# A change to a kernel

A Trainium2 kernel in Tile. Each change is traced through the code before it is run; then its result is given, and at the end why.

## The inputs

The reference program's inputs, by name, type and shape:

~~~text
x: float32 [16, 512, 512]
ctx_768: float32 [16, 120, 384]
g_xattn: float32 [1]
g_ffn: float32 [1]
L0_xattn_Wq: float32 [512, 512]
L0_xattn_bq: float32 [512]
L0_xattn_Wk: float32 [384, 512]
L0_xattn_bk: float32 [512]
L0_xattn_Wv: float32 [384, 512]
L0_xattn_bv: float32 [512]
L0_xattn_Wo: float32 [512, 512]
L0_xattn_bo: float32 [512]
L0_ffn_weight_q: int8 [512, 512]
L0_ffn_weight_scale: float32 [512]
L0_ffn_bias: float32 [512]
~~~

## The kernel

This version passes the check below. Lines that stand in the diff are not repeated here, as marked.

~~~python
from contextlib import ExitStack
import concourse.bass as bass
import concourse.tile as tile
from concourse import mybir, bass_isa
from concourse.masks import make_identity
from concourse._compat import with_exitstack
FP = mybir.dt.float32
HP = mybir.dt.float16
I8 = mybir.dt.int8
I32 = mybir.dt.int32
AF = mybir.ActivationFunctionType
ALU = mybir.AluOpType
AX = mybir.AxisListType
PSUM = bass.MemoryType.PSUM
B, S, D, DC, KV = 16, 512, 512, 384, 120
NS = S // 128
NJ = 4
NG = 4
# ... lines 19 to 24 stand in the diff
def flamingo(ctx, tc, x, y, g_x, g_f, Wq, bq, Wk, bk, Wv, bv, Wo, bo, w8, wsc, fb, out):
# ... lines 26 to 36 stand in the diff
    ps_s = ctx.enter_context(tc.tile_pool(name="ps_s", bufs=1, space=PSUM))
    ps_o = ctx.enter_context(tc.tile_pool(name="ps_o", bufs=1, space=PSUM))
    ps_g = ctx.enter_context(tc.tile_pool(name="ps_g", bufs=4, space=PSUM))
    x_v = x.rearrange("b (p s) d -> b p s d", s=NS)
    o_v = out.rearrange("b (p s) d -> b p s d", s=NS)
    xt = {}
    def load_x(b):
        xt[b] = xp.tile([128, NS, D], FP, tag="x", name=f"x{b}")
        sp.dma_start(out=xt[b], in_=x_v[b])
    load_x(0)
    wf_q = [pp.tile([128, 2, D], FP, tag="P", name=f"wfq{i}") for i in range(2)]
    for i in range(2):
        act.dma_start(out=wf_q[i], in_=Wq[256 * i : 256 * i + 256, :].rearrange("(c p) n -> p c n", p=128))
    bias3 = cp.tile([128, 3, NJ], FP)
    for i, v in enumerate((bq, bk, bv)):
        act.dma_start(out=bias3[:, i, :], in_=v.rearrange("(j p) -> p j", p=128))
    gates = cp.tile([128, 2], FP)
    act.dma_start(out=gates[:, 0:1], in_=g_x.partition_broadcast(128))
    act.dma_start(out=gates[:, 1:2], in_=g_f.partition_broadcast(128))
    tg = cp.tile([128, 2], FP)
    act.activation(tg, gates, AF.Tanh)
    mhalf = cp.tile([128, NS], FP)
    pool.memset(mhalf, -0.5)
    magic = cp.tile([128, 1], FP)
    pool.memset(magic, MAGIC)
    ident = cp.tile([128, 128], HP)
    make_identity(nc, ident)
    sel = cp.tile([KV, NG, 32], FP)
    pool.memset(sel, 0.0)
# ... lines 66 to 76 stand in the diff
    part = cp.tile([128, 8], FP)
    def amax(dst, src, ax):
        dve.tensor_reduce(dst, src, ax, ALU.max, apply_absolute_value=True)
    for i in range(2):
        amax(part[:, i : i + 1], wf_q[i], AX.XY)
    dve.tensor_tensor(stat[:, 0:1], part[:, 0:1], part[:, 1:2], ALU.max)
    amax(stat[:, 1:2], bias3[:, 0, :], AX.X)
    pool.partition_all_reduce(sall[:, 0:2], stat[:, 0:2], 128, bass_isa.ReduceOp.max)
    def pow2(dst, src):
        dve.tensor_scalar(dst, src, 1e-12, None, ALU.max)
        dve.tensor_single_scalar(dst.bitcast(I32), dst.bitcast(I32), EXPMASK, ALU.bitwise_and)
    tq = cp.tile([128, 1], FP)
    dve.scalar_tensor_tensor(tq, sall[:, 1:2], 1.0 / 512, sall[:, 0:1], ALU.mult, ALU.add)
    p_q = cp.tile([128, 1], FP)
    pow2(p_q, tq)
    s_q = cp.tile([128, 1], FP)
    dve.reciprocal(s_q, p_q)
    dve.tensor_scalar(s_q, s_q, 8.0, None, ALU.mult)
    bq4 = cp.tile([128, NJ], FP)
    dve.tensor_scalar(bq4, bias3[:, 0, :], s_q, 4.0, ALU.mult, ALU.mult)
    w_q = cp.tile([128, 2, CQ, D], HP)
    w_k = cp.tile([128, 2, CK, D], HP)
    w_v = cp.tile([128, 2, CK, D], HP)
    w_o = cp.tile([128, 2, CQ, D], HP)
    def split(wt, c0, n, src, s):
        act.activation(wt[:, 0, c0 : c0 + n, :], src, AF.Copy, scale=s)
        dve.scalar_tensor_tensor(
            wt[:, 1, c0 : c0 + n, :], src, s, wt[:, 0, c0 : c0 + n, :], ALU.mult, ALU.subtract
        )
    for i in range(2):
        split(w_q, 2 * i, 2, wf_q[i], s_q)
    y_f = y.rearrange("b k d -> (b k d)").rearrange("(p f) -> p f", p=128)
    NYF = B * KV * DC // 128
    yp = cp.tile([128, 6], FP)
    for i in range(6):
        yt = qsp.tile([128, NYF // 6], FP, tag="qs", name=f"ys{i}")
        sp.dma_start(out=yt, in_=y_f[:, i * (NYF // 6) : (i + 1) * (NYF // 6)])
        amax(yp[:, i : i + 1], yt, AX.X)
    amax(stat[:, 7:8], yp, AX.X)
    def load_k(w, nm):
        ts = [pp.tile([128, 2, D], FP, tag="P", name=f"wf{nm}{i}") for i in range(2)]
        act.dma_start(out=ts[0], in_=w[0:256, :].rearrange("(c p) n -> p c n", p=128))
        act.dma_start(out=ts[1][:, 0:1, :], in_=w[256:384, :].rearrange("(c p) n -> p c n", p=128))
        return ts
    wf_k = load_k(Wk, "k")
    wf_v = load_k(Wv, "v")
    for i, ts in ((2, wf_k), (4, wf_v)):
        amax(part[:, i : i + 1], ts[0], AX.XY)
        amax(part[:, i + 1 : i + 2], ts[1][:, 0, :], AX.X)
        dve.tensor_tensor(stat[:, i : i + 1], part[:, i : i + 1], part[:, i + 1 : i + 2], ALU.max)
    amax(stat[:, 3:4], bias3[:, 1, :], AX.X)
    amax(stat[:, 5:6], bias3[:, 2, :], AX.X)
    wf_o = [hp.tile([128, 2, D], FP, tag=t, name=f"wfo{i}") for i, t in enumerate(("oh", "ol"))]
    for j in range(NJ):
        for i in range(2):
            act.dma_start(
                out=wf_o[i][32 * j : 32 * j + 32],
                in_=Wo[128 * j + 64 * i : 128 * j + 64 * i + 64, :].rearrange("(g d) n -> d g n", d=32),
            )
    for i in range(2):
        amax(part[:, i : i + 1], wf_o[i], AX.XY)
    dve.tensor_tensor(stat[:, 6:7], part[:, 0:1], part[:, 1:2], ALU.max)
    pool.partition_all_reduce(sall[:, 2:8], stat[:, 2:8], 128, bass_isa.ReduceOp.max)
    pv = cp.tile([128, 6], FP)
    dve.tensor_scalar(pv[:, 0:1], sall[:, 2:3], 1e-12, None, ALU.max)
    dve.tensor_scalar(pv[:, 1:2], sall[:, 4:5], 1e-12, None, ALU.max)
    dve.tensor_scalar(pv[:, 2:4], sall[:, 6:8], 1e-12, None, ALU.max)
    ay = cp.tile([128, 1], FP)
    dve.tensor_scalar(ay, sall[:, 7:8], float(DC), None, ALU.mult)
    dve.scalar_tensor_tensor(pv[:, 4:5], sall[:, 2:3], ay, sall[:, 3:4], ALU.mult, ALU.add)
    dve.scalar_tensor_tensor(pv[:, 5:6], sall[:, 4:5], ay, sall[:, 5:6], ALU.mult, ALU.add)
    pow2(pv, pv)
    iv = cp.tile([128, 6], FP)
    dve.reciprocal(iv, pv)
    s8 = cp.tile([128, 4], FP)
    dve.tensor_scalar(s8, iv[:, 0:4], 8.0, None, ALU.mult)
    s_y = s8[:, 3:4]
    py64 = cp.tile([128, 1], FP)
    dve.tensor_scalar(py64, pv[:, 3:4], 1.0 / 64, None, ALU.mult)
    s_k = cp.tile([128, 1], FP)
    dve.tensor_scalar(s_k, iv[:, 4:5], 2.0 ** 9, None, ALU.mult)
    c_k = cp.tile([128, 1], FP)
    dve.scalar_tensor_tensor(c_k, pv[:, 0:1], py64, s_k, ALU.mult, ALU.mult)
    c_v = cp.tile([128, 1], FP)
    dve.tensor_tensor(c_v, pv[:, 1:2], py64, ALU.mult)
    bks = cp.tile([128, NJ], FP)
    dve.tensor_scalar(bks, bias3[:, 1, :], s_k, None, ALU.mult)
    s_o = cp.tile([128, 1], FP)
    dve.tensor_scalar(s_o, iv[:, 5:6], 2.0 ** 13, None, ALU.mult)
    c_o = cp.tile([128, 1], FP)
    dve.scalar_tensor_tensor(c_o, pv[:, 5:6], 2.0 ** -16, pv[:, 2:3], ALU.mult, ALU.mult)
    dve.tensor_tensor(c_o, c_o, tg[:, 0:1], ALU.mult)
    e_s = cp.tile([128, 1], FP)
    dve.scalar_tensor_tensor(e_s, pv[:, 4:5], (32.0 ** -0.5) / (32.0 * 512.0), p_q, ALU.mult, ALU.mult)
    split(w_k, 0, 2, wf_k[0], s8[:, 0:1])
    split(w_k, 2, 1, wf_k[1][:, 0:1, :], s8[:, 0:1])
    split(w_v, 0, 2, wf_v[0], s8[:, 1:2])
    split(w_v, 2, 1, wf_v[1][:, 0:1, :], s8[:, 1:2])
    for i in range(2):
        split(w_o, 2 * i, 2, wf_o[i], s8[:, 2:3])
    bvb = cp.tile([KV, D], FP)
    act.dma_start(out=bvb, in_=bv.partition_broadcast(KV))
    bob = cp.tile([128, D], FP)
    act.dma_start(out=bob, in_=bo.partition_broadcast(128))
    wsg = cp.tile([128, D], FP)
    act.dma_start(out=wsg, in_=wsc.partition_broadcast(128))
    fbb = cp.tile([128, D], FP)
    act.dma_start(out=fbb, in_=fb.partition_broadcast(128))
    dve.tensor_scalar(bob, bob, tg[:, 0:1], None, ALU.mult)
    dve.tensor_scalar(wsg, wsg, tg[:, 1:2], None, ALU.mult)
    dve.tensor_scalar(fbb, fbb, tg[:, 1:2], None, ALU.mult)
    w8t = pp.tile([128, CQ * D // 4], I32, tag="P", name="w8t")
    act.dma_start(out=w8t.rearrange("p (c n) -> p c n", c=CQ), in_=w8.rearrange("(c p) n -> p c n", p=128))
    w8h = pp.tile([128, CQ * D], HP, tag="P", name="w8h")
    pool.tensor_copy(w8h, w8t.bitcast(I8))
# ... lines 192 to 268 stand in the diff
                for c in range(CK):
                    for (wi, yi) in ((0, 0), (0, 1), (1, 0)):
                        pe.matmul(
                            pk[:, j, :], w_k[:, wi, c, 128 * j : 128 * j + 128], yT[:, yi, c, 0:KV],
# ... lines 273 to 295 stand in the diff
                    pe.matmul(
# ... lines 297 to 515 stand in the diff
    "L0_ffn_weight_scale", "L0_ffn_bias",
]
def build(nc, args):
    with tile.TileContext(nc) as tc, tc.manual_schedule():
        flamingo(tc, *args)
def kernel(**inputs):
    import numpy as _np
    import concourse.bacc as _bacc
    from concourse.bass_utils import run_bass_kernel_spmd as _run
    nc = _bacc.Bacc("TRN2", target_bir_lowering=False, num_devices=1)
    arrays, args = {}, []
    for name in _INS:
        a = _np.ascontiguousarray(inputs[name])
        if a.dtype.itemsize == 1:
            a = a.view(_np.int32)
        arrays[f"in_{name}_dram"] = a
        args.append(
            nc.dram_tensor(f"in_{name}_dram", a.shape, mybir.dt.from_np(a.dtype), kind="ExternalInput").ap()
        )
    args.append(nc.dram_tensor("out_0_dram", (B, S, D), FP, kind="ExternalOutput").ap())
    build(nc, args)
    r = _run(nc, [arrays], core_ids=[0])
    return r.results[0]["out_0_dram"]
~~~

## The check

Each version is built for the chip and then run in the instruction-level simulator with its race detector on. The run must end, and the outputs must be finite and agree with the reference within bounds. A version can fail by a data race, a semaphore race, a deadlock, NaN or inf, wrong values, a read of memory that it has not written, or a refusal by the build. The simulator fills memory that was never written with NaN and refuses most reads of bytes that still belong to an earlier tile. Tile gives a tile its slot at its first write; tiles of one tag take their slots in the order in which the code first writes them, while other ready work may be reordered; a deadlock over slots is found when the kernel is built.

## Change 1, to the kernel above

~~~diff
--- before.py
+++ after.py
@@ -19,6 +19,10 @@
 CQ = D // 128
 CK = DC // 128
 MAGIC = 12582912.0
+PERIOD = 44.0
+XBUFS = 5
+QSBUFS = 5
+XQ_SHARED = True
 MSH = 2.0 ** -15
 EXPMASK = 0x7F800000
 @with_exitstack
@@ -26,11 +30,11 @@
     nc = tc.nc
     act, dve, pool, pe, sp = nc.scalar, nc.vector, nc.gpsimd, nc.tensor, nc.sync
     cp = ctx.enter_context(tc.tile_pool(name="const", bufs=1))
-    xp = ctx.enter_context(tc.tile_pool(name="xp", bufs=4))
+    xp = ctx.enter_context(tc.tile_pool(name="xp", bufs=XBUFS))
     fp = ctx.enter_context(tc.tile_pool(name="fp", bufs=2))
     ffp = ctx.enter_context(tc.tile_pool(name="ffp", bufs=4))
     hp = ctx.enter_context(tc.tile_pool(name="hp", bufs=1))
-    qsp = ctx.enter_context(tc.tile_pool(name="qsp", bufs=6))
+    qsp = ctx.enter_context(tc.tile_pool(name="qsp", bufs=QSBUFS))
     pp = ctx.enter_context(tc.tile_pool(name="pp", bufs=4))
     op = ctx.enter_context(tc.tile_pool(name="op", bufs=4))
     sm = ctx.enter_context(tc.tile_pool(name="sm", bufs=3))
@@ -66,11 +70,11 @@
     for g in range(NG):
         pool.memset(sel[:, g].rearrange("p (a b) -> p a b", b=NG)[:, :, g : g + 1], 1.0)
     ks = [cp.tile([97, NG, NJ, KV], HP, name=f"ks{i}") for i in range(2)]
-    kd = [cp.tile([128, NJ, NG, KV], HP, name=f"kd{i}") for i in range(2)]
+    kd = cp.tile([128, NJ, NG, KV], HP)
+    pool.memset(kd, 0.0)
     yhl = cp.tile([128, 2, DC], HP)
     for i in range(2):
         pool.memset(ks[i][96:97], -(2.0 ** 15))
-        pool.memset(kd[i], 0.0)
     pool.memset(yhl, 0.0)
     stat = cp.tile([128, 8], FP)
     sall = cp.tile([128, 8], FP)
@@ -192,77 +196,85 @@
     w_f = cp.tile([128, CQ * CQ, 128], HP)
     sp.dma_start_transpose(w_f, w8h)
     w_fv = w_f.rearrange("p (o i) n -> p i o n", i=CQ)
+    plan = []
+    def at(t, f, *args):
+        plan.append((t, len(plan), f, args))
     def rstd_of(mv, tagp):
-        ve = sm.tile([128, NS], FP, tag=tagp + "ve")
+        ve = sm.tile([128, NS], FP, tag=tagp + "ve", name="ve")
         pool.tensor_scalar(ve, mv[:, :, 1], 1e-5, None, ALU.add)
-        r0 = sm.tile([128, NS], FP, tag=tagp + "r0")
+        r0 = sm.tile([128, NS], FP, tag=tagp + "r0", name="r0")
         pool.tensor_tensor(r0, ve, mhalf, ALU.pow)
-        t = sm.tile([128, NS], FP, tag=tagp + "t")
+        t = sm.tile([128, NS], FP, tag=tagp + "t", name="t")
         pool.tensor_tensor(t, r0, r0, ALU.mult)
         pool.tensor_tensor(t, t, ve, ALU.mult)
         pool.tensor_scalar(t, t, -0.5, 1.5, ALU.mult, ALU.add)
         return r0, t
-    xT = {}
-    def stage_A(b):
-        st = sm.tile([128, NS, 6], FP, tag="st1", name="st1")
-        mv = sm.tile([128, NS, 2], FP, tag="mv1", name="mv1")
-        r4 = sm.tile([128, NS], FP, tag="r4", name="r4")
+    xT, V, QS, qhl, OT = {}, {}, {}, {}, {}
+    def plan_A(b, T):
         box = {}
-        items = []
         def stats(s):
-            def f():
-                dve.bn_stats(st[:, s, :], xt[b][:, s, :])
-                dve.bn_aggr(mv[:, s, :], st[:, s, :])
-            return f
-        def scal():
-            for k in ("xh", "xl"):
-                box[k] = hp.tile([128, NS, D], HP, tag=k, name=k)
-            r0, t = rstd_of(mv, "a")
-            dve.scalar_tensor_tensor(r4, r0, 4.0, t, ALU.mult, ALU.mult)
+            if s == 0:
+                box["st"] = sm.tile([128, NS, 6], FP, tag="st1", name="st1")
+                box["mv"] = sm.tile([128, NS, 2], FP, tag="mv1", name="mv1")
+            dve.bn_stats(box["st"][:, s, :], xt[b][:, s, :])
+            dve.bn_aggr(box["mv"][:, s, :], box["st"][:, s, :])
+        def scal1():
+            box["rt"] = rstd_of(box["mv"], "a")
+        def scal2():
+            box["r4"] = sm.tile([128, NS], FP, tag="r4", name="r4")
+            dve.scalar_tensor_tensor(box["r4"], box["rt"][0], 4.0, box["rt"][1], ALU.mult, ALU.mult)
         def norm(s):
-            def f():
-                xf = ffp.tile([128, D], FP, tag="f", name="xf")
-                dve.tensor_scalar(
-                    xf, xt[b][:, s, :], mv[:, s, 0:1], r4[:, s : s + 1], ALU.subtract, ALU.mult
-                )
-                xh, xl = box["xh"], box["xl"]
-                act.activation(xh[:, s, :], xf, AF.Copy)
-                pool.tensor_tensor(xl[:, s, :], xf, xh[:, s, :], ALU.subtract)
-                pool.tensor_tensor(xt[b][:, s, :], xt[b][:, s, :], bob, ALU.add)
-            return f
+            box["xf", s] = ffp.tile([128, D], FP, tag="f", name="xf")
+            dve.tensor_scalar(
+                box["xf", s], xt[b][:, s, :], box["mv"][:, s, 0:1], box["r4"][:, s : s + 1],
+                ALU.subtract, ALU.mult,
+            )
+        def high(s):
+            if s == 0:
+                box["xh"] = hp.tile([128, NS, D], HP, tag="xh", name="xh")
+            act.activation(box["xh"][:, s, :], box["xf", s], AF.Copy)
+        def low(s):
+            if s == 0:
+                box["xl"] = hp.tile([128, NS, D], HP, tag="xl", name="xl")
+            pool.tensor_tensor(box["xl"][:, s, :], box["xf", s], box["xh"][:, s, :], ALU.subtract)
+        def addb(s):
+            pool.tensor_tensor(xt[b][:, s, :], xt[b][:, s, :], bob, ALU.add)
+        def tr(i):
+            t = hp.tile([128, NS * CQ, 128], HP, tag=f"xT{i}", name=f"xT{i}")
+            sp.dma_start_transpose(t, box[("xh", "xl")[i]].rearrange("p s d -> p (s d)"))
+            xT[b, i] = t.rearrange("d (s c) p -> d c s p", c=CQ)
+        if b:
+            at(T - 66, load_x, b)
+        for s in range(NS):
+            at(T - 60 + s, stats, s)
+        at(T - 55.9, scal1)
+        at(T - 54.5, scal2)
+        for s in range(NS):
+            at(T - 54 + 2.5 * s, norm, s)
+            at(T - 53.4 + 2.5 * s, high, s)
+            at(T - 52.7 + 2.5 * s, low, s)
+            at(T - 22 + 3 * s, addb, s)
+        at(T - 44.5, tr, 0)
+        at(T - 43.5, tr, 1)
+    def plan_K(b, T):
+        i = b % 2
+        box = {}
+        def ld():
+            box["y"] = hp.tile([KV, DC], FP, tag="y", name="yt")
+            sp.dma_start(out=box["y"], in_=y[b])
+        def yhigh():
+            act.activation(yhl[0:KV, 0, :], box["y"], AF.Copy, scale=s_y[0:KV])
+        def ylow():
+            dve.scalar_tensor_tensor(
+                yhl[0:KV, 1, :], box["y"], s_y[0:KV], yhl[0:KV, 0, :], ALU.mult, ALU.subtract
+            )
         def tr():
-            t = [hp.tile([128, NS * CQ, 128], HP, tag=f"xT{i}", name=f"xT{i}") for i in range(2)]
-            sp.dma_start_transpose(t[0], box["xh"].rearrange("p s d -> p (s d)"))
-            sp.dma_start_transpose(t[1], box["xl"].rearrange("p s d -> p (s d)"))
-            xT[b] = [v.rearrange("d (s c) p -> d c s p", c=CQ) for v in t]
-        for s in range(NS):
-            items.append((b - 1.55 + 0.05 * s, stats(s)))
-        items.append((b - 1.36, scal))
-        for s in range(NS):
-            items.append((b - 1.34 + 0.08 * s, norm(s)))
-        items.append((b - 1.0, tr))
-        return items
-    V = {}
-    kst = {}
-    def stage_K(b):
-        i = b % 2
-        def ld():
-            yt = hp.tile([KV, DC], FP, tag="y", name="yt")
-            sp.dma_start(out=yt, in_=y[b])
-            kst["y", b] = yt
-        def sp_():
-            yt = kst["y", b]
-            act.activation(yhl[0:KV, 0, :], yt, AF.Copy, scale=s_y[0:KV])
-            dve.scalar_tensor_tensor(
-                yhl[0:KV, 1, :], yt, s_y[0:KV], yhl[0:KV, 0, :], ALU.mult, ALU.subtract
-            )
-            yT = hp.tile([128, 2, CK, 128], HP, tag="yT", name="yT")
+            box["yT"] = hp.tile([128, 2, CK, 128], HP, tag="yT", name="yT")
             sp.dma_start_transpose(
-                yT.rearrange("d h c p -> d (h c) p"), yhl.rearrange("p h d -> p (h d)")
-            )
-            kst["yT", b] = yT
+                box["yT"].rearrange("d h c p -> d (h c) p"), yhl.rearrange("p h d -> p (h d)")
+            )
         def kproj():
-            yT = kst["yT", b]
+            yT = box["yT"]
             pk = ps_g.tile([128, NJ, KV], FP, tag="g", name="pk")
             for j in range(NJ):
                 n = 0
@@ -273,23 +285,30 @@
                             start=n == 0, stop=n == 3 * CK - 1,
                         )
                         n += 1
-            kf = hp.tile([128, NJ, KV], FP, tag="kf", name="kf")
+            box["pk"] = pk
+        def kfull():
+            box["kf"] = hp.tile([128, NJ, KV], FP, tag="kf", name="kf")
             dve.scalar_tensor_tensor(
-                kf, pk, c_k, bks.unsqueeze(2).to_broadcast([128, NJ, KV]), ALU.mult, ALU.add
-            )
-            kh = hp.tile([128, NJ, KV], HP, tag="kh", name="kh")
-            act.activation(kh, kf, AF.Copy)
-            kl = hp.tile([128, NJ, KV], HP, tag="kl", name="kl")
-            pool.tensor_tensor(kl, kf, kh, ALU.subtract)
-            for g in range(NG):
-                r = slice(32 * g, 32 * g + 32)
-                sp.dma_start(out=kd[i][r, :, g, :], in_=kh[r])
-                sp.dma_start(out=ks[i][0:32, g], in_=kh[r])
-                sp.dma_start(out=ks[i][32:64, g], in_=kh[r])
-                sp.dma_start(out=ks[i][64:96, g], in_=kl[r])
+                box["kf"], box["pk"], c_k, bks.unsqueeze(2).to_broadcast([128, NJ, KV]),
+                ALU.mult, ALU.add,
+            )
+        def khigh():
+            box["kh"] = hp.tile([128, NJ, KV], HP, tag="kh", name="kh")
+            act.activation(box["kh"], box["kf"], AF.Copy)
+        def klow():
+            box["kl"] = hp.tile([128, NJ, KV], HP, tag="kl", name="kl")
+            pool.tensor_tensor(box["kl"], box["kf"], box["kh"], ALU.subtract)
+        def dkd(g):
+            r = slice(32 * g, 32 * g + 32)
+            sp.dma_start(out=kd[r, :, g, :], in_=box["kh"][r])
+        def dks(g):
+            r = slice(32 * g, 32 * g + 32)
+            sp.dma_start(out=ks[i][0:32, g], in_=box["kh"][r])
+            sp.dma_start(out=ks[i][32:64, g], in_=box["kh"][r])
+            sp.dma_start(out=ks[i][64:96, g], in_=box["kl"][r])
         def vproj():
-            yT = kst["yT", b]
-            pvv = ps_g.tile([KV, D], FP, tag="g", name="pvv")
+            yT = box["yT"]
+            box["pv"] = pvv = ps_g.tile([KV, D], FP, tag="g", name="pvv")
             n = 0
             for c in range(CK):
                 for (yi, wi) in ((0, 0), (0, 1), (1, 0)):
@@ -297,219 +316,231 @@
                         pvv, yT[:, yi, c, 0:KV], w_v[:, wi, c, :], start=n == 0, stop=n == 3 * CK - 1
                     )
                     n += 1
+        def vfull():
             V[b] = fp.tile([KV, D], FP, tag="V", name="V")
-            dve.scalar_tensor_tensor(V[b], pvv, c_v[0:KV], bvb, ALU.mult, ALU.add)
-        return [(b - 2.0, ld), (b - 1.5, sp_), (b - 1.05, kproj), (b - 0.3, vproj)]
-    QS = {}
-    qhl = {}
-    def stage_Q(b):
-        items = []
-        qh = fp.tile([128, NJ, S], HP, tag="qh", name="qh")
-        ql = hp.tile([128, NJ, S], HP, tag="xl", name="ql")
-        qhl[b] = qh
+            dve.scalar_tensor_tensor(V[b], box["pv"], c_v[0:KV], bvb, ALU.mult, ALU.add)
+        at(T - 72, ld)
+        at(T - 58, yhigh)
+        at(T - 57, ylow)
+        at(T - 56, tr)
+        at(T - 52, kproj)
+        at(T - 49.8, kfull)
+        at(T - 49, khigh)
+        at(T - 48.4, klow)
+        for g in range(NG):
+            at(T - 48.3 + 0.7 * g, dkd, g)
+            at(T - 42 + 2 * g, dks, g)
+        at(T - 14, vproj)
+        at(T - 11.5, vfull)
+    def plan_Q(b, T):
+        box = {}
         def proj(j):
-            def f():
-                pq = ps_g.tile([128, S], FP, tag="g", name="pq")
-                n = 0
-                for c in range(CQ):
-                    for (wi, xi) in ((0, 0), (0, 1), (1, 0)):
-                        pe.matmul(
-                            pq.rearrange("p (s t) -> p s t", t=128),
-                            w_q[:, wi, c, 128 * j : 128 * j + 128], xT[b][xi][:, c],
-                            start=n == 0, stop=n == 3 * CQ - 1,
-                        )
-                        n += 1
-                act.activation(qh[:, j, :], pq, AF.Identity, bias=bq4[:, j : j + 1])
-                dve.scalar_tensor_tensor(
-                    ql[:, j, :], pq, bq4[:, j : j + 1], qh[:, j, :], ALU.add, ALU.subtract
-                )
-            return f
-        def stack():
-            for g in range(NG):
-                t = qsp.tile([97, NJ, S], HP, tag="qs", name=f"qs{b}_{g}")
-                QS[b, g] = t
-                r = slice(32 * g, 32 * g + 32)
-                sp.dma_start(out=t[0:32], in_=qh[r])
-                sp.dma_start(out=t[32:64], in_=ql[r])
-                sp.dma_start(out=t[64:96], in_=qh[r])
+            box["p", j] = pq = ps_g.tile([128, S], FP, tag="g", name="pq")
+            n = 0
+            for c in range(CQ):
+                for (wi, xi) in ((0, 0), (0, 1), (1, 0)):
+                    pe.matmul(
+                        pq.rearrange("p (s t) -> p s t", t=128),
+                        w_q[:, wi, c, 128 * j : 128 * j + 128], xT[b, xi][:, c],
+                        start=n == 0, stop=n == 3 * CQ - 1,
+                    )
+                    n += 1
+        def high(j):
+            if j == 0:
+                qhl[b] = fp.tile([128, NJ, S], HP, tag="qh", name="qh")
+            act.activation(qhl[b][:, j, :], box["p", j], AF.Identity, bias=bq4[:, j : j + 1])
+        def low(j):
+            if j == 0:
+                box["ql"] = hp.tile([128, NJ, S], HP, tag="xl", name="ql")
+            dve.scalar_tensor_tensor(
+                box["ql"][:, j, :], box["p", j], bq4[:, j : j + 1], qhl[b][:, j, :],
+                ALU.add, ALU.subtract,
+            )
+        def stack(g):
+            t = qsp.tile([97, NJ, S], HP, tag="qs", name=f"qs{b}_{g}")
+            QS[b, g] = t
+            r = slice(32 * g, 32 * g + 32)
+            sp.dma_start(out=t[0:32], in_=qhl[b][r])
+            sp.dma_start(out=t[32:64], in_=box["ql"][r])
+            sp.dma_start(out=t[64:96], in_=qhl[b][r])
+        def mx(j, s):
+            box["m", j, s] = pm = ps_g.tile([128, NG, KV], FP, tag="g", name="pm")
+            pe.matmul(pm, qhl[b][:, j, 128 * s : 128 * s + 128], kd[:, j], start=True, stop=True)
+        def red(j, s):
+            if j == 0 and s == 0:
+                box["M"] = sm.tile([128, NS, NG, NJ], FP, tag="M", name="M")
+            dve.tensor_reduce(box["M"][:, s, :, j], box["m", j, s], AX.X, ALU.max)
+        def mh():
+            box["Mh"] = sm.tile([128, NS, NG * NJ], HP, tag="Mh", name="Mh")
+            dve.tensor_scalar(box["Mh"], box["M"].rearrange("p s g j -> p s (g j)"), MSH, None, ALU.mult)
+        def mt():
+            box["pmt"] = pmt = ps_g.tile([16, S], FP, tag="g", name="pmt")
+            for s in range(NS):
+                pe.matmul(pmt[:, 128 * s : 128 * s + 128], box["Mh"][:, s, :], ident, start=True, stop=True)
+        def me():
+            box["mT"] = hp.tile([16, S], HP, tag="mT", name="mT")
+            act.activation(box["mT"], box["pmt"], AF.Copy)
+        def row(g):
+            sp.dma_start(out=QS[b, g][96:97], in_=box["mT"][4 * g : 4 * g + 4, :])
         for j in range(NJ):
-            items.append((b - 0.9 + 0.14 * j, proj(j)))
-        items.append((b - 0.45, stack))
-        return items
-    def stage_C(b):
+            t = T - 40 + 6.5 * j
+            at(t, proj, j)
+            at(t + 2.8, high, j)
+            at(t + 3.5, low, j)
+            for s in range(NS):
+                at(t + 4 + 1.4 * s, mx, j, s)
+                at(t + 4.4 + 1.4 * s, red, j, s)
+        for g in range(NG):
+            at(T - 16.3 + 2 * g, stack, g)
+            at(T - 8.3 + 0.7 * g, row, g)
+        at(T - 11.4, mh)
+        at(T - 11.0, mt)
+        at(T - 10.5, me)
+    def plan_D(b, T):
         i = b % 2
-        items = []
-        M = sm.tile([128, NS, NG, NJ], FP, tag="M", name="M")
-        def mx(j, s):
-            def f():
-                pm = ps_g.tile([128, NG, KV], FP, tag="g", name="pm")
-                pe.matmul(
-                    pm, qhl[b][:, j, 128 * s : 128 * s + 128], kd[i][:, j], start=True, stop=True
-                )
-                dve.tensor_reduce(M[:, s, :, j], pm, AX.X, ALU.max)
-            return f
-        def row():
-            Mh = sm.tile([128, NS, NG * NJ], HP, tag="Mh", name="Mh")
-            dve.tensor_scalar(Mh, M.rearrange("p s g j -> p s (g j)"), MSH, None, ALU.mult)
-            pmt = ps_g.tile([16, S], FP, tag="g", name="pmt")
-            for s in range(NS):
-                pe.matmul(pmt[:, 128 * s : 128 * s + 128], Mh[:, s, :], ident, start=True, stop=True)
-            mT = hp.tile([16, S], HP, tag="mT", name="mT")
-            act.activation(mT, pmt, AF.Copy)
-            for g in range(NG):
-                sp.dma_start(out=QS[b, g][96:97], in_=mT[4 * g : 4 * g + 4, :])
-        for j in range(NJ):
-            for s in range(NS):
-                items.append((b - 0.7 + 0.14 * j + 0.03 * s, mx(j, s)))
-        items.append((b - 0.1, row))
-        return items
-    den = {}
-    Ou = {}
-    OT = {}
-    def stage_D(b):
-        i = b % 2
-        items = []
+        box = {}
         P = {}
         def sc(g, h):
-            def f():
-                pss = ps_s.tile([KV, 2, S], FP, tag="s", name="pss")
-                for k in range(2):
-                    j = 2 * h + k
-                    pe.matmul(pss[:, k, :], ks[i][:, g, j, :], QS[b, g][:, j, :], start=True, stop=True)
-                P[g, h] = pp.tile([KV, 2, S], FP, tag="P", name="P")
-                act.activation(P[g, h], pss, AF.Exp, scale=e_s[0:KV])
-            return f
+            box["s", g, h] = pss = ps_s.tile([KV, 2, S], FP, tag="s", name="pss")
+            for k in range(2):
+                j = 2 * h + k
+                pe.matmul(pss[:, k, :], ks[i][:, g, j, :], QS[b, g][:, j, :], start=True, stop=True)
+        def ex(g, h):
+            P[g, h] = pp.tile([KV, 2, S], FP, tag="P", name="P")
+            act.activation(P[g, h], box["s", g, h], AF.Exp, scale=e_s[0:KV])
         def av(g):
-            def f():
-                if g == 0:
-                    den[b] = ps_o.tile([128, S], FP, tag="den", name="den")
-                po = ps_o.tile([128, S], FP, tag="o", name="po")
-                for j in range(NJ):
-                    r = slice(32 * j, 32 * j + 32)
-                    pe.matmul(po[r], V[b][:, 128 * j + 32 * g : 128 * j + 32 * g + 32],
-                              P[g, j // 2][:, j % 2, :], start=True, stop=True,
-                              tile_position=(0, 32 * j))
-                for j in range(NJ):
-                    r = slice(32 * j, 32 * j + 32)
-                    pe.matmul(den[b][r], sel[:, g, :], P[g, j // 2][:, j % 2, :],
-                              start=g == 0, stop=g == NG - 1, tile_position=(0, 32 * j))
-                Ou[b, g] = op.tile([128, S], FP, tag="ou", name="ou")
-                act.activation(Ou[b, g], po, AF.Copy, scale=s_o)
-            return f
+            if g == 0:
+                box["den"] = ps_o.tile([128, S], FP, tag="den", name="den")
+            box["o"] = po = ps_o.tile([128, S], FP, tag="o", name="po")
+            for j in range(NJ):
+                r = slice(32 * j, 32 * j + 32)
+                pe.matmul(po[r], V[b][:, 128 * j + 32 * g : 128 * j + 32 * g + 32],
+                          P[g, j // 2][:, j % 2, :], start=True, stop=True, tile_position=(0, 32 * j))
+            for j in range(NJ):
+                r = slice(32 * j, 32 * j + 32)
+                pe.matmul(box["den"][r], sel[:, g, :], P[g, j // 2][:, j % 2, :],
+                          start=g == 0, stop=g == NG - 1, tile_position=(0, 32 * j))
+        def ev(g):
+            box["u", g] = op.tile([128, S], FP, tag="ou", name="ou")
+            act.activation(box["u", g], box["o"], AF.Copy, scale=s_o)
         def rec():
-            rc = hp.tile([128, S], FP, tag="rc", name="rc")
-            dve.reciprocal(rc, den[b])
-            Ou[b, "rc"] = rc
-            OT[b] = [hp.tile([128, NG, S], HP, tag=t, name=t) for t in ("oh", "ol")]
-        def fin(g):
-            def f():
-                R = ffp.tile([128, D], FP, tag="f", name="R")
-                dve.stream_shuffle(R, Ou[b, "rc"], [g] * 32)
-                o = Ou[b, g]
-                pool.tensor_tensor(o, o, R, ALU.mult)
-                act.activation(OT[b][0][:, g, :], o, AF.Copy)
-                pool.tensor_tensor(OT[b][1][:, g, :], o, OT[b][0][:, g, :], ALU.subtract)
-            return f
+            box["rc"] = hp.tile([128, S], FP, tag="rc", name="rc")
+            dve.reciprocal(box["rc"], box["den"])
+        def shuf(g):
+            box["R", g] = ffp.tile([128, D], FP, tag="f", name="R")
+            dve.stream_shuffle(box["R", g], box["rc"], [g] * 32)
+        def mul(g):
+            pool.tensor_tensor(box["u", g], box["u", g], box["R", g], ALU.mult)
+        def high(g):
+            if g == 0:
+                OT[b, 0] = hp.tile([128, NG, S], HP, tag="oh", name="oh")
+            act.activation(OT[b, 0][:, g, :], box["u", g], AF.Copy)
+        def low(g):
+            if g == 0:
+                OT[b, 1] = hp.tile([128, NG, S], HP, tag="ol", name="ol")
+            pool.tensor_tensor(OT[b, 1][:, g, :], box["u", g], OT[b, 0][:, g, :], ALU.subtract)
         for g in range(NG):
             for h in range(2):
-                items.append((b + 0.24 * g + 0.12 * h, sc(g, h)))
-            items.append((b + 0.24 * g + 0.25, av(g)))
-        items.append((b + 1.0, rec))
-        for g in range(NG):
-            items.append((b + 1.02 + 0.04 * g, fin(g)))
-        return items
-    def stage_W(b):
-        items = []
-        st = sm.tile([128, NS, 6], FP, tag="st2", name="st2")
-        mv = sm.tile([128, NS, 2], FP, tag="mv2", name="mv2")
-        am = sm.tile([128, NS], FP, tag="am", name="am")
-        nm = sm.tile([128, NS], FP, tag="nm", name="nm")
-        xs = sm.tile([128, NS], FP, tag="xs", name="xs")
-        qs = sm.tile([128, NS], FP, tag="qsc", name="qsc")
-        xc = hp.tile([128, NS, D], FP, tag="xc", name="xc")
+                t = T + 5.5 * (2 * g + h)
+                at(t, sc, g, h)
+                at(t + 0.6, ex, g, h)
+            at(T + 5.5 * (2 * g + 1) + 2.6, av, g)
+            at(T + 5.5 * (2 * g + 1) + 4.7, ev, g)
+            at(T + 46.8 + 2.0 * g, shuf, g)
+            at(T + 47.5 + 2.5 * g, mul, g)
+            at(T + 48.9 + 2.5 * g, high, g)
+            at(T + 50.1 + 2.5 * g, low, g)
+        at(T + 43.3, rec)
+    def plan_W(b, T):
         box = {}
         def wo(s):
-            def f():
-                pw = ps_g.tile([128, D], FP, tag="g", name="pw")
-                n = 0
-                for g in range(NG):
-                    for (oi, wi) in ((0, 0), (0, 1), (1, 0)):
-                        pe.matmul(pw, OT[b][oi][:, g, 128 * s : 128 * s + 128], w_o[:, wi, g, :],
-                                  start=n == 0, stop=n == 3 * NG - 1)
-                        n += 1
-                x1 = xt[b][:, s, :]
-                dve.scalar_tensor_tensor(x1, pw, c_o, x1, ALU.mult, ALU.add)
-                dve.bn_stats(st[:, s, :], x1)
-                dve.bn_aggr(mv[:, s, :], st[:, s, :])
-                pool.tensor_scalar(nm[:, s : s + 1], mv[:, s, 0:1], -1.0, None, ALU.mult)
-                act.activation(xc[:, s, :], x1, AF.Identity, bias=nm[:, s : s + 1])
-                amax(am[:, s : s + 1], xc[:, s, :], AX.X)
-                pool.tensor_tensor(x1, x1, fbb, ALU.add)
-            return f
-        def scal():
-            box["q"] = hp.tile([128, NS, D], HP, tag="xT0", name="xq")
-            r0, t = rstd_of(mv, "w")
-            r = sm.tile([128, NS], FP, tag="r2", name="r2")
-            pool.tensor_tensor(r, r0, t, ALU.mult)
+            box["w", s] = pw = ps_g.tile([128, D], FP, tag="g", name="pw")
+            n = 0
+            for g in range(NG):
+                for (oi, wi) in ((0, 0), (0, 1), (1, 0)):
+                    pe.matmul(pw, OT[b, oi][:, g, 128 * s : 128 * s + 128], w_o[:, wi, g, :],
+                              start=n == 0, stop=n == 3 * NG - 1)
+                    n += 1
+        def res(s):
+            x1 = xt[b][:, s, :]
+            dve.scalar_tensor_tensor(x1, box["w", s], c_o, x1, ALU.mult, ALU.add)
+            if s == 0:
+                for k, n in (("st", 6), ("mv", 2)):
+                    box[k] = sm.tile([128, NS, n], FP, tag=k + "2", name=k)
+                for k in ("am", "nm"):
+                    box[k] = sm.tile([128, NS], FP, tag=k, name=k)
+            dve.bn_stats(box["st"][:, s, :], x1)
+            dve.bn_aggr(box["mv"][:, s, :], box["st"][:, s, :])
+        def neg(s):
+            pool.tensor_scalar(box["nm"][:, s : s + 1], box["mv"][:, s, 0:1], -1.0, None, ALU.mult)
+        def cen(s):
+            if s == 0:
+                box["xc"] = hp.tile([128, NS, D], FP, tag="xc", name="xc")
+            act.activation(box["xc"][:, s, :], xt[b][:, s, :], AF.Identity, bias=box["nm"][:, s : s + 1])
+        def mxa(s):
+            amax(box["am"][:, s : s + 1], box["xc"][:, s, :], AX.X)
+        def addb(s):
+            pool.tensor_tensor(xt[b][:, s, :], xt[b][:, s, :], fbb, ALU.add)
+        def scal1():
+            r0, t = rstd_of(box["mv"], "w")
+            box["r"] = sm.tile([128, NS], FP, tag="r2", name="r2")
+            pool.tensor_tensor(box["r"], r0, t, ALU.mult)
+        def scal2():
             a = sm.tile([128, NS], FP, tag="a2", name="a2")
-            pool.tensor_tensor(a, am, r, ALU.mult)
+            dve.tensor_tensor(a, box["am"], box["r"], ALU.mult)
             dve.tensor_scalar(a, a, 1e-6, None, ALU.max)
-            pool.tensor_scalar(xs, a, 1.0 / 127.0, None, ALU.mult)
+            box["xs"] = sm.tile([128, NS], FP, tag="xs", name="xs")
+            pool.tensor_scalar(box["xs"], a, 1.0 / 127.0, None, ALU.mult)
             ra = sm.tile([128, NS], FP, tag="ra", name="ra")
             dve.reciprocal(ra, a)
-            dve.scalar_tensor_tensor(qs, ra, 127.0, r, ALU.mult, ALU.mult)
+            box["qs"] = sm.tile([128, NS], FP, tag="qsc", name="qsc")
+            dve.scalar_tensor_tensor(box["qs"], ra, 127.0, box["r"], ALU.mult, ALU.mult)
         def quant(s):
-            def f():
-                act.activation(xc[:, s, :], xc[:, s, :], AF.Identity, bias=magic, scale=qs[:, s : s + 1])
-                dve.tensor_scalar(box["q"][:, s, :], xc[:, s, :], MAGIC, None, ALU.subtract)
-            return f
+            xc = box["xc"]
+            act.activation(xc[:, s, :], xc[:, s, :], AF.Identity, bias=magic, scale=box["qs"][:, s : s + 1])
+        def integ(s):
+            if s == 0:
+                box["q"] = hp.tile([128, NS, D], HP, tag="xT0" if XQ_SHARED else "xq", name="xq")
+            dve.tensor_scalar(box["q"][:, s, :], box["xc"][:, s, :], MAGIC, None, ALU.subtract)
         def tr():
             box["T"] = hp.tile([128, NS * CQ, 128], HP, tag="xqT", name="xqT")
             sp.dma_start_transpose(box["T"], box["q"].rearrange("p s d -> p (s d)"))
         def ffn(s):
-            def f():
-                pf = ps_g.tile([128, D], FP, tag="g", name="pf")
-                for c in range(CQ):
-                    pe.matmul(pf.rearrange("p (o n) -> p o n", n=128), box["T"][:, s * CQ + c, :],
-                              w_fv[:, c], start=c == 0, stop=c == CQ - 1)
-                t = ffp.tile([128, D], FP, tag="f", name="t")
-                dve.scalar_tensor_tensor(t, pf, xs[:, s : s + 1], wsg, ALU.mult, ALU.mult)
-                pool.tensor_tensor(xt[b][:, s, :], xt[b][:, s, :], t, ALU.add)
-            return f
+            box["f", s] = pf = ps_g.tile([128, D], FP, tag="g", name="pf")
+            for c in range(CQ):
+                pe.matmul(pf.rearrange("p (o n) -> p o n", n=128), box["T"][:, s * CQ + c, :],
+                          w_fv[:, c], start=c == 0, stop=c == CQ - 1)
+        def deq(s):
+            box["t", s] = ffp.tile([128, D], FP, tag="f", name="t")
+            dve.scalar_tensor_tensor(
+                box["t", s], box["f", s], box["xs"][:, s : s + 1], wsg, ALU.mult, ALU.mult
+            )
+        def fin(s):
+            pool.tensor_tensor(xt[b][:, s, :], xt[b][:, s, :], box["t", s], ALU.add)
         def store():
             sp.dma_start(out=o_v[b], in_=xt[b])
         for s in range(NS):
-            items.append((b + 1.22 + 0.1 * s, wo(s)))
-        items.append((b + 1.61, scal))
-        for s in range(NS):
-            items.append((b + 1.63 + 0.05 * s, quant(s)))
-        items.append((b + 1.85, tr))
-        for s in range(NS):
-            items.append((b + 1.98 + 0.08 * s, ffn(s)))
-        items.append((b + 2.3, store))
-        return items
-    todo = []
+            t = T + 60 + 6.2 * s
+            at(t, wo, s)
+            at(t + 2.7, res, s)
+            at(t + 4.1, neg, s)
+            at(t + 4.3, cen, s)
+            at(t + 5.0, mxa, s)
+            at(T + 87 + 1.3 * s, addb, s)
+            at(T + 86.7 + 0.9 * s, quant, s)
+            at(T + 87.5 + 0.9 * s, integ, s)
+            at(T + 95.5 + 4 * s, ffn, s)
+            at(T + 96.6 + 4 * s, deq, s)
+            at(T + 97.4 + 4 * s, fin, s)
+        at(T + 83.2, scal1)
+        at(T + 85.8, scal2)
+        at(T + 91, tr)
+        at(T + 111, store)
     for b in range(B):
-        if b:
-            todo.append((b - 1.69, lambda b=b: load_x(b)))
-        todo += [(b - 1.56, "A", b), (b - 2.01, "K", b), (b - 0.91, "Q", b), (b - 0.71, "C", b),
-                 (b - 0.001, "D", b), (b + 1.21, "W", b)]
-    import heapq
-    stages = {"A": stage_A, "K": stage_K, "Q": stage_Q, "C": stage_C, "D": stage_D, "W": stage_W}
-    h = []
-    n = 0
-    for it in todo:
-        h.append((round(it[0], 5), n, it[1:]))
-        n += 1
-    heapq.heapify(h)
-    while h:
-        _, _, it = heapq.heappop(h)
-        if callable(it[0]):
-            it[0]()
-        else:
-            for k, f in stages[it[0]](it[1]):
-                heapq.heappush(h, (round(k, 5), n, (f,)))
-                n += 1
+        for p in (plan_A, plan_K, plan_Q, plan_D, plan_W):
+            p(b, PERIOD * b)
+    for _, _, f, args in sorted(plan, key=lambda p: p[:2]):
+        f(*args)
 _INS = [
     "x", "ctx_768", "g_xattn", "g_ffn", "L0_xattn_Wq", "L0_xattn_bq", "L0_xattn_Wk", "L0_xattn_bk",
     "L0_xattn_Wv", "L0_xattn_bv", "L0_xattn_Wo", "L0_xattn_bo", "L0_ffn_weight_q",
~~~

### Trace

1. The hunks in order.
 - Constants: `PERIOD = 44.0`, `XBUFS = 5`, `QSBUFS = 5`, `XQ_SHARED = True`.
 - Pools: `xp` goes from 4 to 5 slots, `qsp` from 6 to 5.
 - `kd` becomes one tile instead of two, zeroed once.
 - The stage functions become `plan_A`, `plan_K`, `plan_Q`, `plan_D`, `plan_W`. Each small action gets a time through `at`, and they run in the order of `sorted(plan, key=lambda p: p[:2])`.
 - First writes of `xh`, `xl`, `ql`, `oh`, `ol`, `xc`, `xq`, `M` move into the action that writes them. PSUM tiles stay in `ps_g` (4), `ps_s` and `ps_o`.
 - `a2` moves from `pool` to `dve`.

2. Space: is +8192 − 4096 − 3840 = +256 bytes a partition affordable?
 - `const`: 54784 in large tiles (weights 28672, `ks` 7680, `kd` 3840, `yhl` 1536, `ident` 256, `sel` 512, four bias rows 8192, `w_f` 4096) plus 832 in small padded ones, so 55616.
 - `xp` 40960, `fp` 12288, `ffp` 8192, `qsp` 20480, `pp` 16384, `op` 8192.
 - `hp`: 4×4096 (`xh`, `xl`, `xT0`, `xT1`), `y` 1536, `yT` 1536, `kf` 1920, `kh` and `kl` 960 each, `mT` 1024, `rc` 2048, `oh` and `ol` 8192, `xc` 8192, `xqT` 4096, together 46848.
 - `sm`: 1088 × 3 = 3264.
 - Total 212224. The Trainium skill gives about 208 KiB usable, 212992. It fits with a few hundred bytes spare, only because `xq` shares tag `xT0`. PSUM is 2 + 2 + 4 = 8 banks.

3. Single `kd`: can batch b+1 overwrite it while b reads? The last `mx` of b is at T−40+19.5+4+4.2 = T−12.3, and the next `dkd` is at T+44−48.3 = T−4.3. The reads are written first in program order, so the write is a tracked WAR. The off-diagonal zeros come from `pool.memset(kd, 0.0)` and are never overwritten. Closed.

4. `x` with 5 slots: `load_x` at T−66, `store` at T+111. Batch b+5 loads at T+154, after the store of b. Batch b+4 loads at T+110 into the fifth slot. Fine.

5. `qs` with 5 slots: tile g is written from T−16.3+2g and last read by `sc(g,1)` at T+11g+5.5, that is 5.5, 16.5, 27.5, 38.5. The next batch starts at T+27.7, with only g=3 still held, so four slots are free for four tiles. In setup the six `ys` tiles of 3840 bytes are each reduced at once.

6. `ps_g`, offsets modulo 44: `pq` [4,7.5], [10.5,14], [17,20.5], [23.5,27]; `pw` [16,18.7], [22.2,24.9], [28.4,31.1], [34.6,37.3]; `pf` [7.5,8.6] and every 4 after; `pvv` [30,32.5]; `pmt` [33,33.5]; `pk` [36,38.2]; each `mx` lasts 0.4. For the tightest `pq`, at 17, the next tiles are at 17.3, 18.7, 19.5 and 21, so the fourth follows its release at 20.5. For `pw` at 22.2: 22.4, 23.5, 23.8, then 25.2, after 24.9. Four slots suffice.

7. Other one-slot tags.
 - `xl`: `xl` T−52.7 to T−43.5, `ql` T−36.5 to T−10.3, next `xl` T−8.7. In order.
 - `yT`: T−56 to T−14, next T−12.
 - `kh`: T−49 to T−36, next T−5.
 - `oh`: T+48.9 to T+78.6, next T+92.9.
 - `xc`: T+64.3 to T+90.2, next T+108.3.
 - `xT1`: T−43.5 to T−20.5, next T+0.5.
 - `den`: T+8.1 to T+43.3, next T+52.1.
 - `ou`, four slots: the first `ev` of the next batch at T+54.2 follows `low(0)` at T+50.1.
 - `V`, two slots: T−11.5 to T+41.1, next T+32.5 takes the other slot.

8. Tag `xT0`, one slot, holds two kinds of tile. `xT0` of batch b is first written by `tr(0)` at T−44.5 and last read by `proj(3)` at T−20.5. `xq` of batch b is first written by `integ(0)` at T+87.5, further by `integ(1..3)` at 88.4, 89.3, 90.2, and read by `sp.dma_start_transpose(box["T"], ...)` at T+91.
 Does an `xT0` fall inside [T+87.5, T+91]? Batch b+2 writes at T+43.5 and is done at T+67.5: clear. Batch b+3 writes at T+132−44.5 = T+87.5. That is an exact tie.

9. The tie is broken by `len(plan)`. Batch b is planned before b+3, and all these numbers are exact in floating point, so `integ(0)` of b comes first, then `tr(0)` of b+3. First trip: b=0, t=87.5, against `xT0` of batch 3. Middle: b=6, t=351.5, batch 9. Last: b=12 with batch 15.

10. Consequence. `xq` of batch 0 takes the slot. The next writer of the tag is `sp.dma_start_transpose(t, ...)` for `xT0` of batch 3, which needs `xq` released. The release depends on every accessor of `xq`: three more `integ` writes and the transpose at T+91. That last transpose is also on `sp`, and stands after the waiting one in the written order. SP would wait for an instruction behind itself. The old times kept these apart: `xq` was used from b+1.63 to b+1.85, and the next `xT0` came at b+2.0.

11. Can reordering close it? The transpose of `xq` needs only the `integ` results and `xqT`, whose last readers were far earlier, so a scheduler free to hoist it would escape. But `build` enters `tc.manual_schedule()`, and the whole plan of times exists to fix the order. The inside of that call is not printed; its name points to the written order being kept.

12. Remaining places: `dve.tensor_tensor(a, box["am"], box["r"], ...)` has legal SBUF operands, both written earlier. `box` names are each set in an action with an earlier time (`rt` −55.9 before −54.5, `r4` before `norm` at −54, `nm` at +2.7 before `neg` at +4.1 and `cen` at +4.3). `addb` with `bob` at T−22 follows `norm`, ending at T−46.5. Nothing else fails.

13. Weighing: the only fault found is the one-slot cycle on tag `xT0` at t = 87.5, certain if written order holds on SP, and found when the kernel is built. The remaining doubt is whether the scheduler may move the `xq` transpose ahead. The forecast is a deadlock.

Verdict before the run: it deadlocks (chance of passing: 22 in 100).

### Result

The version deadlocked.

~~~text
DeadlockException: Deadlock detected!
Tile xT0_1453 (needed by I-1454, InstDmaTransposeAnt from kernel.py::244) is waiting for a slot of tag 'xT0' (without tag= or offset=, a tile's tag is its name) of pool 'hp' (bufs=1); all of that tag's slots are held by xq_1451.
If the tiles on a line above must be live at the same time, raise bufs= for their tag or give some of them another tag.
  line 567, in kernel: build(nc, args)
  line 550, in build: with tile.TileContext(nc) as tc, tc.manual_schedule():
~~~

## Trying a fix

Steps 8 to 11 found this fault. `xq_1451` is batch 0's `xq`; `xT0_1453`, needed by `I-1454`, is likely batch 3's, after the tie at 87.5. A repair must place `tr(0)` after time 91 yet before `proj(0)` at T−40, within the space budget.

~~~diff
--- before.py
+++ after.py
@@ -255,5 +255,5 @@
             at(T - 52.7 + 2.5 * s, low, s)
             at(T - 22 + 3 * s, addb, s)
-        at(T - 44.5, tr, 0)
+        at(T - 40.5, tr, 0)
         at(T - 43.5, tr, 1)
     def plan_K(b, T):
~~~

For batch b+3 the transpose now stands at T+91.5, after the `xq` transpose at T+91 and before `proj(0)` at T+92. Batch b+2 has left the slot by T+67.5. `xh` lives until T−40.5, well before its next write at T−9.4; `xT1` keeps its time and no bytes are added. The counts for the other tags hold. The remaining risk is a race or wrong value that the build failure hid, which seems less likely than a pass. Chance of passing: 84 in 100.

The patched version passed the check.

The run confirms that the order of the `xT0` and `xq` transposes cures the fault for the check; the patched version was not run on a chip. It gives up 4 units of planned lead before `proj(0)`, keeps `xh` longer and puts `tr(1)` ahead of `tr(0)`. "A repair must place `tr(0)`" is too strong: `tag="xT0" if XQ_SHARED else "xq"` offers another place, if about 3500 more bytes are freed.

## Why change 1 failed

A tag of one slot passes on only after every accessor of its tile is done, which is how Tile releases a tile; the message shows `xq_1451` still holding the slot. That first writes of one tag keep their written order comes from the check's statement. So no use of a tile may have to wait for the next tile's first write; here the last read of `xq` stands behind that write on SP, in an order that is kept.

The original kernel shared the tag too, but `xq` ran from b+1.63 to b+1.85 and the next `xT0` came at b+2.0.

On a chip. The build stops while the instructions are being ordered, so no program exists and nothing reaches a chip.

The trace in hindsight. Steps 8 to 10 decided the case, and they hold. Step 1 says that first writes of tiles such as `xc`, `M` and `ql` move into the action that writes them; what moves is their `tile()` calls, since the first writes already stood in such actions. Step 11 rested on an unseen `manual_schedule`; the result settles that the transpose at T+91 was not moved ahead to escape. Step 2's total of 212224 stays the same in the patched version, which changes one time and no tile. The patched version keeps the rest of the plan, step 5's five `qs` slots and the shared tag included.

To carry over. When a time-keyed plan replaces an issue order and a one-slot tag is shared by two kinds of tile, lay each kind's first write and last use on one axis over all batches, and resolve equal times by the tie-break. A first write between another tile's first write and last use deadlocks the build when a remaining use of that tile cannot run before the blocked write, as when it stands behind it on the same engine in an order that is kept.
